# Folding of the product tiles in the quad rounds, moved from a GpSimd add to accumulating DMAs, with the semaphore counts adapted

A Trainium2 kernel in raw Bass, reviewed for correctness before it was run.

## The reference

~~~python
import numpy as np
import jax
import jax.numpy as jnp
def _softmax(x, axis=-1):
    return jax.nn.softmax(x, axis=axis)
def _gelu(x):
    return jax.nn.gelu(x, approximate=True)
def _silu(x):
    return jax.nn.silu(x)
def _sigmoid(x):
    return jax.nn.sigmoid(x)
def _layernorm(x, axis=-1, eps=1e-05):
    m = jnp.mean(x, axis=axis, keepdims=True)
    v = jnp.var(x, axis=axis, keepdims=True)
    return (x - m) / jnp.sqrt(v + eps)
def _scatter_add(tgt, idx, src, axis=0):
    return tgt.at[idx].add(src)
def _segment_sum(src, seg, n):
    return jax.ops.segment_sum(src, seg, n)
kernel_name = 'mk_dlrm_tower_d1_rec_r8_2623c5'
def setup_inputs(seed: int=0):
    np.random.seed(seed)
    _w = jnp.asarray
    def _rec_inputs():
        import jax
        import jax.numpy as jnp
        _tk = jax.random.key(seed)
        dense_ctx = jax.random.normal(jax.random.fold_in(_tk, 190), (512, 16), jnp.float32)
        ids = jnp.stack([jax.random.randint(jax.random.fold_in(_tk, 200 + f), (512,), 0, v, jnp.int32) for f, v in enumerate([125000, 12500, 1000, 1000, 1000, 125000, 1250, 12500, 1250, 12500, 12500, 125000, 1000, 12500, 1250, 12500, 1250, 1000, 1250, 1250, 1250, 1250, 1250, 1250, 1000, 1250, 12500, 1000, 1000, 1000, 1250, 1250, 1000, 1000, 1000, 1000, 1000, 1000, 1250, 1250])], axis=1)
        tbl_0 = 0.05 * jax.random.normal(jax.random.fold_in(_tk, 500 + 0), (125000, 64), jnp.float32)
        tbl_1 = 0.05 * jax.random.normal(jax.random.fold_in(_tk, 500 + 1), (12500, 64), jnp.float32)
        tbl_2 = 0.05 * jax.random.normal(jax.random.fold_in(_tk, 500 + 2), (1000, 64), jnp.float32)
        tbl_3 = 0.05 * jax.random.normal(jax.random.fold_in(_tk, 500 + 3), (1000, 64), jnp.float32)
        tbl_4 = 0.05 * jax.random.normal(jax.random.fold_in(_tk, 500 + 4), (1000, 64), jnp.float32)
        tbl_5 = 0.05 * jax.random.normal(jax.random.fold_in(_tk, 500 + 5), (125000, 64), jnp.float32)
        tbl_6 = 0.05 * jax.random.normal(jax.random.fold_in(_tk, 500 + 6), (1250, 64), jnp.float32)
        tbl_7 = 0.05 * jax.random.normal(jax.random.fold_in(_tk, 500 + 7), (12500, 64), jnp.float32)
        tbl_8 = 0.05 * jax.random.normal(jax.random.fold_in(_tk, 500 + 8), (1250, 64), jnp.float32)
        tbl_9 = 0.05 * jax.random.normal(jax.random.fold_in(_tk, 500 + 9), (12500, 64), jnp.float32)
        tbl_10 = 0.05 * jax.random.normal(jax.random.fold_in(_tk, 500 + 10), (12500, 64), jnp.float32)
        tbl_11 = 0.05 * jax.random.normal(jax.random.fold_in(_tk, 500 + 11), (125000, 64), jnp.float32)
        tbl_12 = 0.05 * jax.random.normal(jax.random.fold_in(_tk, 500 + 12), (1000, 64), jnp.float32)
        tbl_13 = 0.05 * jax.random.normal(jax.random.fold_in(_tk, 500 + 13), (12500, 64), jnp.float32)
        tbl_14 = 0.05 * jax.random.normal(jax.random.fold_in(_tk, 500 + 14), (1250, 64), jnp.float32)
        tbl_15 = 0.05 * jax.random.normal(jax.random.fold_in(_tk, 500 + 15), (12500, 64), jnp.float32)
        tbl_16 = 0.05 * jax.random.normal(jax.random.fold_in(_tk, 500 + 16), (1250, 64), jnp.float32)
        tbl_17 = 0.05 * jax.random.normal(jax.random.fold_in(_tk, 500 + 17), (1000, 64), jnp.float32)
        tbl_18 = 0.05 * jax.random.normal(jax.random.fold_in(_tk, 500 + 18), (1250, 64), jnp.float32)
        tbl_19 = 0.05 * jax.random.normal(jax.random.fold_in(_tk, 500 + 19), (1250, 64), jnp.float32)
        tbl_20 = 0.05 * jax.random.normal(jax.random.fold_in(_tk, 500 + 20), (1250, 64), jnp.float32)
        tbl_21 = 0.05 * jax.random.normal(jax.random.fold_in(_tk, 500 + 21), (1250, 64), jnp.float32)
        tbl_22 = 0.05 * jax.random.normal(jax.random.fold_in(_tk, 500 + 22), (1250, 64), jnp.float32)
        tbl_23 = 0.05 * jax.random.normal(jax.random.fold_in(_tk, 500 + 23), (1250, 64), jnp.float32)
        tbl_24 = 0.05 * jax.random.normal(jax.random.fold_in(_tk, 500 + 24), (1000, 64), jnp.float32)
        tbl_25 = 0.05 * jax.random.normal(jax.random.fold_in(_tk, 500 + 25), (1250, 64), jnp.float32)
        tbl_26 = 0.05 * jax.random.normal(jax.random.fold_in(_tk, 500 + 26), (12500, 64), jnp.float32)
        tbl_27 = 0.05 * jax.random.normal(jax.random.fold_in(_tk, 500 + 27), (1000, 64), jnp.float32)
        tbl_28 = 0.05 * jax.random.normal(jax.random.fold_in(_tk, 500 + 28), (1000, 64), jnp.float32)
        tbl_29 = 0.05 * jax.random.normal(jax.random.fold_in(_tk, 500 + 29), (1000, 64), jnp.float32)
        tbl_30 = 0.05 * jax.random.normal(jax.random.fold_in(_tk, 500 + 30), (1250, 64), jnp.float32)
        tbl_31 = 0.05 * jax.random.normal(jax.random.fold_in(_tk, 500 + 31), (1250, 64), jnp.float32)
        tbl_32 = 0.05 * jax.random.normal(jax.random.fold_in(_tk, 500 + 32), (1000, 64), jnp.float32)
        tbl_33 = 0.05 * jax.random.normal(jax.random.fold_in(_tk, 500 + 33), (1000, 64), jnp.float32)
        tbl_34 = 0.05 * jax.random.normal(jax.random.fold_in(_tk, 500 + 34), (1000, 64), jnp.float32)
        tbl_35 = 0.05 * jax.random.normal(jax.random.fold_in(_tk, 500 + 35), (1000, 64), jnp.float32)
        tbl_36 = 0.05 * jax.random.normal(jax.random.fold_in(_tk, 500 + 36), (1000, 64), jnp.float32)
        tbl_37 = 0.05 * jax.random.normal(jax.random.fold_in(_tk, 500 + 37), (1000, 64), jnp.float32)
        tbl_38 = 0.05 * jax.random.normal(jax.random.fold_in(_tk, 500 + 38), (1250, 64), jnp.float32)
        tbl_39 = 0.05 * jax.random.normal(jax.random.fold_in(_tk, 500 + 39), (1250, 64), jnp.float32)
        _rk = jax.random.fold_in(_tk, 7)
        W_top1 = 0.0354441 * jax.random.normal(jax.random.fold_in(_tk, 801), (796, 512), jnp.float32)
        W_top2 = 0.0441942 * jax.random.normal(jax.random.fold_in(_tk, 802), (512, 256), jnp.float32)
        W_top3 = 0.0625 * jax.random.normal(jax.random.fold_in(_tk, 803), (256, 1), jnp.float32)
        b_top1 = jnp.zeros((512,), jnp.float32)
        b_top2 = jnp.zeros((256,), jnp.float32)
        return (dense_ctx, ids, tbl_0, tbl_1, tbl_2, tbl_3, tbl_4, tbl_5, tbl_6, tbl_7, tbl_8, tbl_9, tbl_10, tbl_11, tbl_12, tbl_13, tbl_14, tbl_15, tbl_16, tbl_17, tbl_18, tbl_19, tbl_20, tbl_21, tbl_22, tbl_23, tbl_24, tbl_25, tbl_26, tbl_27, tbl_28, tbl_29, tbl_30, tbl_31, tbl_32, tbl_33, tbl_34, tbl_35, tbl_36, tbl_37, tbl_38, tbl_39, W_top1, b_top1, W_top2, b_top2, W_top3)
    dense_ctx, ids, tbl_0, tbl_1, tbl_2, tbl_3, tbl_4, tbl_5, tbl_6, tbl_7, tbl_8, tbl_9, tbl_10, tbl_11, tbl_12, tbl_13, tbl_14, tbl_15, tbl_16, tbl_17, tbl_18, tbl_19, tbl_20, tbl_21, tbl_22, tbl_23, tbl_24, tbl_25, tbl_26, tbl_27, tbl_28, tbl_29, tbl_30, tbl_31, tbl_32, tbl_33, tbl_34, tbl_35, tbl_36, tbl_37, tbl_38, tbl_39, W_top1, b_top1, W_top2, b_top2, W_top3 = _rec_inputs()
    def _L0_rec_setup():
        import jax, jax.numpy as jnp
        import numpy as np
        def _pair_indices(num_fields):
            i_idx, j_idx = np.triu_indices(num_fields, k=1)
            return (jnp.asarray(i_idx), jnp.asarray(j_idx))
        key = jax.random.key(seed)
        k1, k2 = jax.random.split(key)
        B, F, D = (256, 40, 64)
        P = F * (F - 1) // 2
        x = jax.random.normal(k1, (B, F, D), dtype=jnp.float32)
        W = jax.random.normal(k2, (P, D, D), dtype=jnp.float32) * (1.0 / np.sqrt(D))
        return {'x': x, 'W': W}
    _L0_rec_all = _L0_rec_setup()
    _L0_rec_in = {k: v for k, v in _L0_rec_all.items() if k in ('W',)}
    del _L0_rec_all
    return {'dense_ctx': dense_ctx, 'ids': ids, 'tbl_0': tbl_0, 'tbl_1': tbl_1, 'tbl_2': tbl_2, 'tbl_3': tbl_3, 'tbl_4': tbl_4, 'tbl_5': tbl_5, 'tbl_6': tbl_6, 'tbl_7': tbl_7, 'tbl_8': tbl_8, 'tbl_9': tbl_9, 'tbl_10': tbl_10, 'tbl_11': tbl_11, 'tbl_12': tbl_12, 'tbl_13': tbl_13, 'tbl_14': tbl_14, 'tbl_15': tbl_15, 'tbl_16': tbl_16, 'tbl_17': tbl_17, 'tbl_18': tbl_18, 'tbl_19': tbl_19, 'tbl_20': tbl_20, 'tbl_21': tbl_21, 'tbl_22': tbl_22, 'tbl_23': tbl_23, 'tbl_24': tbl_24, 'tbl_25': tbl_25, 'tbl_26': tbl_26, 'tbl_27': tbl_27, 'tbl_28': tbl_28, 'tbl_29': tbl_29, 'tbl_30': tbl_30, 'tbl_31': tbl_31, 'tbl_32': tbl_32, 'tbl_33': tbl_33, 'tbl_34': tbl_34, 'tbl_35': tbl_35, 'tbl_36': tbl_36, 'tbl_37': tbl_37, 'tbl_38': tbl_38, 'tbl_39': tbl_39, 'W_top1': W_top1, 'b_top1': b_top1, 'W_top2': W_top2, 'b_top2': b_top2, 'W_top3': W_top3, 'L0_rec_W': _L0_rec_in['W']}
def reference(dense_ctx, ids, tbl_0, tbl_1, tbl_2, tbl_3, tbl_4, tbl_5, tbl_6, tbl_7, tbl_8, tbl_9, tbl_10, tbl_11, tbl_12, tbl_13, tbl_14, tbl_15, tbl_16, tbl_17, tbl_18, tbl_19, tbl_20, tbl_21, tbl_22, tbl_23, tbl_24, tbl_25, tbl_26, tbl_27, tbl_28, tbl_29, tbl_30, tbl_31, tbl_32, tbl_33, tbl_34, tbl_35, tbl_36, tbl_37, tbl_38, tbl_39, W_top1, b_top1, W_top2, b_top2, W_top3, L0_rec_W):
    import jax
    import jax.numpy as jnp
    def _L0_rec_ref(x, W):
        import jax, jax.numpy as jnp
        import numpy as np
        def _pair_indices(num_fields):
            i_idx, j_idx = np.triu_indices(num_fields, k=1)
            return (jnp.asarray(i_idx), jnp.asarray(j_idx))
        B, F, D = x.shape
        i_idx, j_idx = _pair_indices(F)
        vi = x[:, i_idx, :]
        vj = x[:, j_idx, :]
        viW = jnp.einsum('bpd,pde->bpe', vi, W)
        out = jnp.einsum('bpe,bpe->bp', viW, vj)
        return out
    e = jnp.stack([tbl_0[ids[:, 0]], tbl_1[ids[:, 1]], tbl_2[ids[:, 2]], tbl_3[ids[:, 3]], tbl_4[ids[:, 4]], tbl_5[ids[:, 5]], tbl_6[ids[:, 6]], tbl_7[ids[:, 7]], tbl_8[ids[:, 8]], tbl_9[ids[:, 9]], tbl_10[ids[:, 10]], tbl_11[ids[:, 11]], tbl_12[ids[:, 12]], tbl_13[ids[:, 13]], tbl_14[ids[:, 14]], tbl_15[ids[:, 15]], tbl_16[ids[:, 16]], tbl_17[ids[:, 17]], tbl_18[ids[:, 18]], tbl_19[ids[:, 19]], tbl_20[ids[:, 20]], tbl_21[ids[:, 21]], tbl_22[ids[:, 22]], tbl_23[ids[:, 23]], tbl_24[ids[:, 24]], tbl_25[ids[:, 25]], tbl_26[ids[:, 26]], tbl_27[ids[:, 27]], tbl_28[ids[:, 28]], tbl_29[ids[:, 29]], tbl_30[ids[:, 30]], tbl_31[ids[:, 31]], tbl_32[ids[:, 32]], tbl_33[ids[:, 33]], tbl_34[ids[:, 34]], tbl_35[ids[:, 35]], tbl_36[ids[:, 36]], tbl_37[ids[:, 37]], tbl_38[ids[:, 38]], tbl_39[ids[:, 39]]], axis=1)
    z = _L0_rec_ref(e, L0_rec_W)
    z = z.reshape(z.shape[0], -1)
    h = jnp.concatenate([z, dense_ctx], axis=1)
    h = jnp.maximum(h @ W_top1 + b_top1, 0.0)
    h = jnp.maximum(h @ W_top2 + b_top2, 0.0)
    y = h @ W_top3
    return y
_drawn_inputs = setup_inputs
def setup_inputs(seed=0):
    import zlib
    import numpy as np
    out = dict(_drawn_inputs(seed))
    spreads = {'b_top1': (0.0, 0.1), 'b_top2': (0.0, 0.1)}
    factors = {}
    for name, (base, spread) in spreads.items():
        noise = np.random.default_rng([zlib.crc32(name.encode()), seed]).standard_normal(out[name].shape)
        drawn = base * np.exp(spread * noise) if base else spread * noise
        out[name] = jnp.asarray(drawn.astype(out[name].dtype))
    for name, factor in factors.items():
        out[name] = (out[name] * factor).astype(out[name].dtype)
    return out
~~~

## The kernel before

This version passed the check below.

~~~python
from contextlib import ExitStack
import concourse.bass as bass
from concourse import mybir
F32 = mybir.dt.float32
I32 = mybir.dt.int32
ALU = mybir.AluOpType
ACT = mybir.ActivationFunctionType
ROWS = 128
BANK = 512
FIELDS = 40
DIM = 64
BATCH = 512
DENSE = 16
CHUNKS = BATCH // ROWS
UNITS = FIELDS // 2
QUAD = 32
ROUND = 4
DUO_SLOTS = 3
PROD_ROUNDS = 4
PROD_SLOTS = PROD_ROUNDS * ROUND
LAG = 2
GATHER_SLOTS = 4
W_SLOTS = 8
PAIRED = 12
QUADS = (UNITS - PAIRED) // 2
BLOCK_ROUNDS = QUAD // 4
DENSE_AT = 104
GATHERS_A_ROUND = 2
def pair_index(i, j):
    return i * FIELDS - i * (i + 1) // 2 + (j - i - 1)
HOT_FIELDS = [2, 3, 4, 12]
HOT_UNITS = len(HOT_FIELDS) // 2
LANES = 125
HOT_SLOTS = 3
FIELD_ORDER = HOT_FIELDS + [f for f in range(FIELDS) if f not in HOT_FIELDS]
def fields_of(u):
    return FIELD_ORDER[2 * u], FIELD_ORDER[2 * u + 1]
class Plan:
    def __init__(self):
        pairs = []
        for u in range(PAIRED):
            pairs += [("pair", k, u) for k in range(u)]
            if u % 2:
                pairs.append(("own", u - 1, u))
        assert len(pairs) % ROUND == 0
        self.rounds = [pairs[i:i + ROUND] for i in range(0, len(pairs), ROUND)]
        self.quad_start = []
        inside = []
        for c in range(QUADS):
            u = PAIRED + 2 * c
            self.quad_start.append(len(self.rounds))
            inside += [("pair", u, u + 1), ("own", u, u + 1)]
            if len(inside) == ROUND:
                self.rounds.append(inside)
                inside = []
            for k in range(0, u, 2):
                self.rounds.append([("low", k, c), ("low", k + 1, c), ("high", k, c), ("high", k + 1, c)])
        assert not inside
        self.duos = [d for r in self.rounds for d in r]
        self.blocks = -(-len(self.rounds) // BLOCK_ROUNDS)
        self.tail_rows = 4 * (len(self.rounds) - BLOCK_ROUNDS * (self.blocks - 1))
        self.first_shared = self.quad_start[1] - 2
        left = CHUNKS * 2 * (UNITS - PAIRED - 4)
        self.added = []
        for r in range(self.first_shared, len(self.rounds)):
            left -= GATHERS_A_ROUND
            if self.is_quad(r) and (left <= 0 or r % 2 == 0):
                self.added.append(r)
    def is_quad(self, r):
        return self.rounds[r][0][0] == "low"
    def first_round(self, u):
        if u >= PAIRED:
            return self.quad_start[(u - PAIRED) // 2]
        return next(d for d, duo in enumerate(self.duos) if u in duo[1:]) // ROUND
    def transposed_at(self, u):
        if u >= PAIRED:
            return ROUND * (self.first_round(u) - 2 + u % 2)
        return next(d for d, duo in enumerate(self.duos) if u in duo[1:])
    def tile_pairs(self, d, half):
        kind, k, c = self.duos[d]
        if kind == "own":
            a, b = fields_of(c if half else k)
            return ((b, a, slice(0, DIM)), None) if half else (None, (a, b, slice(0, DIM)))
        i = fields_of(k)[half]
        if kind == "pair":
            return tuple((i, j, slice(0, DIM)) for j in fields_of(c))
        part = slice(0, DIM // 2) if kind == "low" else slice(DIM // 2, DIM)
        u = PAIRED + 2 * c
        return tuple((i, j, part) for j in fields_of(u) + fields_of(u + 1))
    def place(self, d, half):
        r, n = divmod(d, ROUND)
        row = 4 * (r % BLOCK_ROUNDS)
        if not self.is_quad(r):
            row += 2 * (n // 2)
        return r // BLOCK_ROUNDS, 2 * (n % 2) + half, row
def dlrm_tower(nc, ids, hot_ids, lane_rows, tables, w1_in, w2_in, head_in, dense_in, w_in, identity, selector, out):
    plan = Plan()
    NBLK = plan.blocks
    H1 = w1_in.shape[2]
    H2 = w2_in.shape[2]
    M1, M2 = H1 // ROWS, H2 // ROWS
    TAIL_K = DENSE_AT + DENSE
    with ExitStack() as ctx:
        def sb(name, shape, dt=F32):
            return ctx.enter_context(nc.sbuf_tensor(name, shape, dt))
        def psum(name, shape):
            return ctx.enter_context(nc.psum_tensor(name, shape, F32))
        def sem(name):
            return ctx.enter_context(nc.semaphore(name))
        ids_sb = sb("ids_sb", [ROWS, CHUNKS, FIELDS], I32)
        ident = sb("ident", [ROWS, ROWS])
        select = sb("select", [ROWS, 2, 2 * QUAD])
        per_lane = lane_rows.shape[1]
        hot_ids_sb = sb("hot_ids_sb", [LANES, HOT_UNITS, 2, BATCH], I32)
        lane_rows_sb = sb("lane_rows_sb", [LANES, per_lane])
        hot_tables = sb("hot_tables", [LANES, HOT_UNITS, 2, per_lane * DIM])
        hot = sb("hot", [LANES, HOT_SLOTS, 2, BATCH])
        gathered = sb("gathered", [ROWS, GATHER_SLOTS, CHUNKS, 2 * DIM])
        x = sb("x", [ROWS, UNITS, BATCH])
        x_quad = sb("x_quad", [ROWS, 2 * QUADS, BATCH])
        w = sb("w", [ROWS, W_SLOTS, ROUND, ROWS])
        prod = sb("prod", [ROWS, PROD_SLOTS, 2, BATCH])
        zT = sb("zT", [ROWS, NBLK, BATCH])
        w1 = sb("w1", [ROWS, NBLK, H1])
        w2 = sb("w2", [ROWS, M1, H2])
        head = sb("head", [ROWS, M1 + 2 * M2])
        y_row = sb("y_row", [1, BATCH])
        h1 = [prod[:, m // 2, m % 2, :] for m in range(M1)]
        h2 = [prod[:, M1 // 2 + m // 2, m % 2, :] for m in range(M2)]
        b1, b2, w3 = head[:, 0:M1], head[:, M1:M1 + M2], head[:, M1 + M2:M1 + 2 * M2]
        y_ps = psum("y_ps", [ROWS, DUO_SLOTS, 2, BANK])
        z_ps = psum("z_ps", [ROWS, BANK])
        t_ps = psum("t_ps", [ROWS, BANK])
        h1_ps = [t_ps[:, :], y_ps[:, 0, 0, :], y_ps[:, 0, 1, :], y_ps[:, 1, 0, :]]
        h2_ps = [y_ps[:, 1, 1, :], y_ps[:, 2, 0, :]]
        out_ps = y_ps[0:1, 2, 1, :]
        assert M1 == len(h1_ps) and M2 == len(h2_ps)
        ids_loaded = sem("ids_loaded")
        ident_loaded = sem("ident_loaded")
        select_loaded = sem("select_loaded")
        head_loaded = sem("head_loaded")
        w1_loaded = sem("w1_loaded")
        dense_loaded = sem("dense_loaded")
        lane_rows_loaded = sem("lane_rows_loaded")
        hot_ids_loaded = [sem(f"hot_ids_loaded{u}") for u in range(HOT_UNITS)]
        hot_tables_loaded = [sem(f"hot_tables_loaded{u}") for u in range(HOT_UNITS)]
        hot_ready = sem("hot_ready")
        hot_used = sem("hot_used")
        w_loaded = [sem(f"w_loaded{s}") for s in range(W_SLOTS)]
        unit_gathered = [sem(f"unit_gathered{s}") for s in range(GATHER_SLOTS)]
        unit_transposed = sem("unit_transposed")
        x_ready = sem("x_ready")
        quad_ready = sem("quad_ready")
        y_ready = sem("y_ready")
        prod_ready = sem("prod_ready")
        added = sem("added")
        summed = sem("summed")
        z_saved = sem("z_saved")
        tail_saved = sem("tail_saved")
        h1_summed = sem("h1_summed")
        h1_ready = sem("h1_ready")
        h2_summed = sem("h2_summed")
        h2_ready = sem("h2_ready")
        out_summed = sem("out_summed")
        out_ready = sem("out_ready")
        out_stored = sem("out_stored")
        block = ctx.enter_context(nc.Block())
        @block.sync
        def _(sp):
            sp.dma_start(ids_sb[:, :, :], ids).then_inc(ids_loaded, 16)
            for u in range(HOT_UNITS):
                sp.dma_start(hot_ids_sb[:, u, :, :],
                             hot_ids[u:u + 1, :, :].broadcast_to([LANES, 2, BATCH])).then_inc(hot_ids_loaded[u], 16)
            sp.dma_start(ident[:, :], identity).then_inc(ident_loaded, 16)
            for r in range(len(plan.rounds)):
                slot = r % W_SLOTS
                if r == 2:
                    sp.wait_ge(x_ready, 1)
                if r >= W_SLOTS:
                    sp.wait_ge(y_ready, ROUND * (r - W_SLOTS + 1))
                sp.dma_start(w[:, slot, :, :], w_in[:, ROUND * r:ROUND * (r + 1), :]).then_inc(w_loaded[slot], 16)
            sp.wait_ge(out_ready, 1)
            sp.dma_start(out.rearrange("b o -> o b"), y_row[:, :]).then_inc(out_stored, 16)
            sp.wait_ge(out_stored, 16)
        @block.gpsimd
        def _(pool):
            pool.wait_ge(ids_loaded, 16)
            def gather(g):
                u, part = divmod(g, 2 * CHUNKS)
                s, c = divmod(part, CHUNKS)
                f = fields_of(u)[s]
                slot = u % GATHER_SLOTS
                if part == 0 and u >= HOT_UNITS + GATHER_SLOTS:
                    pool.wait_ge(unit_transposed, u - HOT_UNITS - GATHER_SLOTS + 1)
                nc.gpsimd.indirect_dma_start(
                    gathered[:, slot, c, s * DIM:(s + 1) * DIM], None, tables[f][:, :],
                    bass.IndirectOffsetOnAxis(ap=ids_sb[:, c, f:f + 1], axis=0),
                ).then_inc(unit_gathered[slot], 16)
            gathers = 2 * CHUNKS * UNITS
            g = 2 * CHUNKS * HOT_UNITS
            while g < 2 * CHUNKS * (PAIRED + 4):
                gather(g)
                g += 1
            for r in range(plan.first_shared, len(plan.rounds)):
                for _ in range(GATHERS_A_ROUND):
                    if g < gathers:
                        gather(g)
                        g += 1
                if r in plan.added:
                    for n in range(2):
                        low = (ROUND * r + n) % PROD_SLOTS
                        high = low + 2
                        pool.wait_ge(prod_ready, ROUND * r + n + 3)
                        nc.gpsimd.tensor_tensor(prod[:, low, :, :], prod[:, low, :, :], prod[:, high, :, :],
                                                ALU.add).then_inc(added, 1)
        @block.scalar
        def _(act):
            act.dma_start(lane_rows_sb[:, :], lane_rows).then_inc(lane_rows_loaded, 16)
            for u in range(HOT_UNITS):
                for s, f in enumerate(fields_of(u)):
                    act.dma_start(hot_tables[:, u, s, :],
                                  tables[f].rearrange("(p q) e -> p (q e)", q=per_lane)).then_inc(
                                      hot_tables_loaded[u], 16)
            act.dma_start(select[:, :, :], selector).then_inc(select_loaded, 16)
            act.dma_start(head[:, :], head_in).then_inc(head_loaded, 16)
            act.dma_start(zT[DENSE_AT:TAIL_K, NBLK - 1, :], dense_in).then_inc(dense_loaded, 16)
            def save_x(u):
                if u < HOT_UNITS:
                    act.wait_ge(hot_used, per_lane * (u + 1))
                else:
                    act.wait_ge(unit_transposed, u - HOT_UNITS + 1)
                nc.scalar.copy(x[:, u, :], t_ps[:, :]).then_inc(x_ready, 1)
                if u >= PAIRED:
                    act.wait_ge(x_ready, u + 1)
                    for s in range(2):
                        for h in range(2):
                            n = 2 * (u % 2) + s
                            last = nc.scalar.copy(x_quad[n * QUAD:(n + 1) * QUAD, u - PAIRED - u % 2 + h, :],
                                                  x[s * DIM + h * QUAD:s * DIM + (h + 1) * QUAD, u, :])
                    last.then_inc(quad_ready, 1)
            def save_z(b):
                act.wait_ge(summed, BLOCK_ROUNDS * (b + 1))
                nc.scalar.copy(zT[:, b, :], z_ps[:, :]).then_inc(z_saved, 1)
            for r in range(len(plan.rounds)):
                for d in range(ROUND * r, ROUND * (r + 1)):
                    for u in range(UNITS):
                        if plan.transposed_at(u) == d:
                            save_x(u)
                if r == 12:
                    act.dma_start(w1[:, :, :], w1_in).then_inc(w1_loaded, 16)
                    act.dma_start(w2[:, :, :], w2_in).then_inc(w1_loaded, 16)
                if (r - LAG) % BLOCK_ROUNDS == BLOCK_ROUNDS - 1 and r >= LAG:
                    save_z((r - LAG) // BLOCK_ROUNDS)
            act.wait_ge(summed, len(plan.rounds))
            nc.scalar.copy(zT[0:3 * QUAD, NBLK - 1, :], z_ps[0:3 * QUAD, :]).then_inc(z_saved, 1)
            act.wait_ge(head_loaded, 16)
            for m in range(M1):
                act.wait_ge(h1_summed, m + 1)
                nc.scalar.activation(h1[m], h1_ps[m], ACT.Relu, bias=b1[:, m:m + 1]).then_inc(h1_ready, 1)
            for m in range(M2):
                act.wait_ge(h2_summed, m + 1)
                nc.scalar.activation(h2[m], h2_ps[m], ACT.Relu, bias=b2[:, m:m + 1]).then_inc(h2_ready, 1)
            act.wait_ge(out_summed, 1)
            nc.scalar.copy(y_row[:, :], out_ps).then_inc(out_ready, 1)
        @block.vector
        def _(dve):
            dve.wait_ge(lane_rows_loaded, 16)
            for u in range(HOT_UNITS):
                dve.wait_ge(hot_ids_loaded[u], 16)
                for q in range(per_lane):
                    n = per_lane * u + q
                    if n >= HOT_SLOTS:
                        dve.wait_ge(hot_used, n - HOT_SLOTS + 1)
                    nc.vector.tensor_scalar(hot[:, n % HOT_SLOTS, :, :], hot_ids_sb[:, u, :, :],
                                            lane_rows_sb[:, q:q + 1], None, ALU.is_equal).then_inc(hot_ready, 1)
            have = {"x": 0, "quads": 0}
            for d, (kind, k, c) in enumerate(plan.duos):
                r = d // ROUND
                if kind in ("low", "high"):
                    if c >= have["quads"]:
                        have["quads"] = c + 1
                        dve.wait_ge(quad_ready, 2 * have["quads"])
                    n = 2 * c if kind == "low" else 2 * c + 1
                    factor = x_quad[:, n:n + 1, :].broadcast_to([ROWS, 2, BATCH])
                else:
                    if c >= have["x"]:
                        have["x"] = c + 1
                        dve.wait_ge(x_ready, have["x"])
                    if kind == "own":
                        factor = x[:, k:k + 2, :]
                    else:
                        factor = x[:, c:c + 1, :].broadcast_to([ROWS, 2, BATCH])
                dve.wait_ge(y_ready, d + 1)
                if d % ROUND == 0 and r >= PROD_ROUNDS:
                    dve.wait_ge(summed, r - PROD_ROUNDS + 1)
                nc.vector.tensor_tensor(prod[:, d % PROD_SLOTS, :, :], y_ps[:, d % DUO_SLOTS, :, :], factor,
                                        ALU.mult).then_inc(prod_ready, 1)
            dve.wait_ge(summed, len(plan.rounds))
            nc.vector.tensor_copy(zT[3 * QUAD:3 * QUAD + plan.tail_rows, NBLK - 1, :],
                                  z_ps[3 * QUAD:3 * QUAD + plan.tail_rows, :]).then_inc(tail_saved, 1)
        @block.tensor
        def _(pe):
            def pick_unit(u):
                pe.wait_ge(hot_tables_loaded[u], 32)
                if u:
                    pe.wait_ge(x_ready, u)
                for q in range(per_lane):
                    n = per_lane * u + q
                    pe.wait_ge(hot_ready, n + 1)
                    for s in range(2):
                        last = nc.tensor.matmul(t_ps[s * DIM:(s + 1) * DIM, :],
                                                hot_tables[:, u, s, q * DIM:(q + 1) * DIM],
                                                hot[:, n % HOT_SLOTS, s, :], start=q == 0, stop=q == per_lane - 1)
                    last.then_inc(hot_used, 1)
            def transpose_unit(u):
                turn = (u - HOT_UNITS) // GATHER_SLOTS + 1
                pe.wait_ge(unit_gathered[u % GATHER_SLOTS], 16 * 2 * CHUNKS * turn)
                pe.wait_ge(x_ready, u)
                for c in range(CHUNKS):
                    last = nc.tensor.transpose(t_ps[:, c * ROWS:(c + 1) * ROWS],
                                               gathered[:, u % GATHER_SLOTS, c, :], ident[:, :])
                last.then_inc(unit_transposed, 1)
            have = {"x": 0}
            def interact(d):
                kind, k, c = plan.duos[d]
                r = d // ROUND
                if d % ROUND == 0:
                    pe.wait_ge(w_loaded[r % W_SLOTS], 16 * (r // W_SLOTS + 1))
                need = (c if kind == "own" else k) + 1
                if need > have["x"]:
                    pe.wait_ge(x_ready, need)
                    have["x"] = need
                if d >= DUO_SLOTS:
                    pe.wait_ge(prod_ready, d - DUO_SLOTS + 1)
                for half in range(2):
                    rows = slice(half * DIM, half * DIM + DIM)
                    u = k + half if kind == "own" else k
                    last = nc.tensor.matmul(y_ps[:, d % DUO_SLOTS, half, :], w[rows, r % W_SLOTS, d % ROUND, :],
                                            x[rows, u, :], start=True, stop=True)
                last.then_inc(y_ready, 1)
            def sum_round(r):
                b, _, row = plan.place(ROUND * r, 0)
                quad = plan.is_quad(r)
                if row == 0 and b:
                    pe.wait_ge(z_saved, b)
                closes = row == QUAD - 4 or r == len(plan.rounds) - 1
                if r in plan.added:
                    pe.wait_ge(added, 2 * (plan.added.index(r) + 1))
                    duos = range(ROUND * r, ROUND * r + 2)
                else:
                    pe.wait_ge(prod_ready, ROUND * (r + 1))
                    duos = range(ROUND * r, ROUND * (r + 1))
                for d in duos:
                    for half in range(2):
                        _, q, row = plan.place(d, half)
                        last = nc.tensor.matmul(z_ps[q * QUAD:(q + 1) * QUAD, :],
                                                select[:, 1 if quad else 0, QUAD - row:2 * QUAD - row],
                                                prod[:, d % PROD_SLOTS, half, :],
                                                start=(r % BLOCK_ROUNDS == 0 and d < ROUND * r + 2),
                                                stop=closes and d >= duos[-1] - 1)
                last.then_inc(summed, 1)
            def layer1(m, blocks):
                for b in blocks:
                    rows = slice(0, TAIL_K if b == NBLK - 1 else ROWS)
                    last = nc.tensor.matmul(h1_ps[m], w1[rows, b, m * ROWS:(m + 1) * ROWS], zT[rows, b, :],
                                            start=(b == 0), stop=(b == NBLK - 1))
                return last
            pe.wait_ge(ident_loaded, 16)
            for r in range(len(plan.rounds)):
                for d in range(ROUND * r, ROUND * (r + 1)):
                    for u in range(UNITS):
                        if plan.transposed_at(u) == d:
                            if u < HOT_UNITS:
                                pick_unit(u)
                            else:
                                transpose_unit(u)
                    interact(d)
                if r == LAG:
                    pe.wait_ge(select_loaded, 16)
                if r >= LAG:
                    sum_round(r - LAG)
            sum_round(len(plan.rounds) - LAG)
            pe.wait_ge(w1_loaded, 32)
            pe.wait_ge(z_saved, NBLK - 1)
            layer1(0, range(NBLK - 1))
            for r in range(len(plan.rounds) - LAG + 1, len(plan.rounds)):
                sum_round(r)
            for m in range(1, M1):
                layer1(m, range(NBLK - 1))
            pe.wait_ge(dense_loaded, 16)
            pe.wait_ge(z_saved, NBLK)
            pe.wait_ge(tail_saved, 1)
            for m in range(M1):
                layer1(m, [NBLK - 1]).then_inc(h1_summed, 1)
            for m in range(M2):
                for k in range(M1):
                    if m == 0:
                        pe.wait_ge(h1_ready, k + 1)
                    last = nc.tensor.matmul(h2_ps[m], w2[:, k, m * ROWS:(m + 1) * ROWS], h1[k],
                                            start=(k == 0), stop=(k == M1 - 1))
                last.then_inc(h2_summed, 1)
            pe.wait_ge(head_loaded, 16)
            for k in range(M2):
                pe.wait_ge(h2_ready, k + 1)
                last = nc.tensor.matmul(out_ps, w3[:, k:k + 1], h2[k], start=(k == 0), stop=(k == M2 - 1))
            last.then_inc(out_summed, 1)
def kernel(**inputs):
    import numpy as np
    import concourse.bacc as bacc
    from concourse.bass_utils import run_bass_kernel_spmd
    plan = Plan()
    identity = np.eye(ROWS, dtype=np.float32)
    selector = np.zeros((ROWS, 2, 2 * QUAD), np.float32)
    for e in range(ROWS):
        selector[e, 0, QUAD + e // DIM] = 1.0
        selector[e, 1, QUAD + e // QUAD] = 1.0
    W = np.asarray(inputs["L0_rec_W"])
    w_rows = np.zeros((ROWS, len(plan.duos), ROWS), np.float32)
    W_top1 = np.asarray(inputs["W_top1"])
    w1_rows = np.zeros((ROWS, plan.blocks, W_top1.shape[1]), np.float32)
    for d in range(len(plan.duos)):
        for half in range(2):
            b, q, row = plan.place(d, half)
            for side, pair in enumerate(plan.tile_pairs(d, half)):
                if pair is None:
                    continue
                i, j, part = pair
                p = pair_index(min(i, j), max(i, j))
                n = part.stop - part.start
                w_rows[half * DIM:(half + 1) * DIM, d, side * n:(side + 1) * n] = (W[p] if i < j else W[p].T)[:, part]
                w1_rows[q * QUAD + row + side, b] = W_top1[p]
    pairs = FIELDS * (FIELDS - 1) // 2
    w1_rows[DENSE_AT:DENSE_AT + DENSE, plan.blocks - 1] = W_top1[pairs:]
    def by_rows(a):
        a = np.asarray(a)
        return a.reshape(-1, ROWS, a.shape[-1] if a.ndim > 1 else 1).transpose(1, 0, 2)
    w2_rows = by_rows(inputs["W_top2"])
    head = np.concatenate([by_rows(inputs[n])[:, :, 0] for n in ("b_top1", "b_top2", "W_top3")], axis=1)
    nc = bacc.Bacc("TRN2", target_bir_lowering=False, num_devices=1)
    arrays = {}
    def given(name, array):
        array = np.ascontiguousarray(array)
        arrays[name] = array
        return nc.dram_tensor(name, array.shape, mybir.dt.from_np(array.dtype), kind="ExternalInput").ap()
    hot_rows = inputs[f"tbl_{HOT_FIELDS[0]}"].shape[0]
    lane_rows = np.arange(hot_rows, dtype=np.float32).reshape(LANES, -1)
    hot_ids = np.asarray(inputs["ids"])[:, HOT_FIELDS].T.reshape(HOT_UNITS, 2, BATCH)
    tables = [given(f"in_tbl_{f}", inputs[f"tbl_{f}"]) for f in range(FIELDS)]
    ids = given("ids_rows", np.asarray(inputs["ids"]).reshape(CHUNKS, ROWS, FIELDS).transpose(1, 0, 2))
    out = nc.dram_tensor("out_0", (BATCH, 1), F32, kind="ExternalOutput").ap()
    dlrm_tower(nc, ids, given("hot_ids", hot_ids), given("lane_rows", lane_rows), tables, given("w1_rows", w1_rows), given("w2_rows", w2_rows), given("head_rows", head),
               given("dense_rows", np.asarray(inputs["dense_ctx"]).T), given("w_rows", w_rows),
               given("identity", identity), given("selector", selector), out)
    r = run_bass_kernel_spmd(nc, [arrays], core_ids=[0])
    return r.results[0]["out_0"]
~~~

## The change

In the chosen quad rounds, each low product tile gets its high partner added to it before TensorE sums the round, which halves the summing matmuls. This version does that add with an accumulating SBUF-to-SBUF DMA from the GpSimd queue instead of an elementwise instruction on the GpSimd cores. Each DMA raises `added` by 16, so TensorE waits for 32 per added round instead of 2. The aim is to free GpSimd and the SBUF port it shares with VectorE.

~~~diff
--- before.py
+++ after.py
@@ -210,10 +210,10 @@
                     for n in range(2):
                         low = (ROUND * r + n) % PROD_SLOTS
                         high = low + 2
                         pool.wait_ge(prod_ready, ROUND * r + n + 3)
-                        nc.gpsimd.tensor_tensor(prod[:, low, :, :], prod[:, low, :, :], prod[:, high, :, :],
-                                                ALU.add).then_inc(added, 1)
+                        pool.dma_start(prod[:, low, :, :], prod[:, high, :, :],
+                                       accum_op=ALU.add).then_inc(added, 16)
         @block.scalar
         def _(act):
             act.dma_start(lane_rows_sb[:, :], lane_rows).then_inc(lane_rows_loaded, 16)
             for u in range(HOT_UNITS):
@@ -344,9 +344,9 @@
                 if row == 0 and b:
                     pe.wait_ge(z_saved, b)
                 closes = row == QUAD - 4 or r == len(plan.rounds) - 1
                 if r in plan.added:
-                    pe.wait_ge(added, 2 * (plan.added.index(r) + 1))
+                    pe.wait_ge(added, 32 * (plan.added.index(r) + 1))
                     duos = range(ROUND * r, ROUND * r + 2)
                 else:
                     pe.wait_ge(prod_ready, ROUND * (r + 1))
                     duos = range(ROUND * r, ROUND * (r + 1))
~~~

## The check

The check is the build for the chip, then a run in the instruction-level simulator with its race detector on. The run must end, and the outputs must be finite and agree with the reference within bounds. The ways it can end:

A. it passes
B. a data race: two accesses to the same memory (SBUF, PSUM or DRAM) that nothing orders, a PSUM bank conflict among them
C. a semaphore race: a wait that different increments can meet, or an increment or clear that is not ordered with a wait and can change what the wait sees
D. deadlock or hang: instructions wait on each other for ever, whether the build finds the cycle, the simulator stops, or the run times out
E. NaN or inf turns up in an output or on the way
F. wrong values: finite, but they differ from the reference by more than the check allows
G. a read of memory that was never written or still holds another tile's data, or an access out of bounds
H. the build refuses the kernel: no space, an operand or instruction that the hardware rules do not allow, or a check of the builder such as low-precision accumulation
I. the chip stops the program with an error

## The review, before the run

**Which rounds are affected.** The 12 paired units give 72 duos, which is 18 rounds. The quads then start at rounds 18, 24, 32 and 40, and there are 50 rounds in all. `first_shared` is 22 and `left` starts at 32, reaching 0 at round 37. `plan.added` is therefore 22, 26, 28, 30, 32, 34, 36, 37, 38, 39, 41 to 49: 19 rounds and 38 DMAs.

**Totals.** 38 × 16 = 608, and the last wait is 32 × 19 = 608. No wait asks for more than arrives.

**Operands.** `prod[:, low, :, :]` and `prod[:, high, :, :]` are both [128, 2, 512] fp32, contiguous within a partition, 1024 elements. The Trainium skill page "DMA: Bandwidth & Descriptors" ties accumulation to the GpSimd queue, which is the queue used. Low slots are 4k and 4k+1 and high slots are +2, so source and destination never overlap. Some doubt remains about the builder's acceptance of `accum_op`.

**Input to the DMA.** `pool.wait_ge(prod_ready, ROUND * r + n + 3)` covers duos 4r+n and 4r+n+2, because VectorE increments in order. Safe.

**Reuse of `prod`.** VectorE overwrites a slot four rounds later, behind `dve.wait_ge(summed, r - PROD_ROUNDS + 1)`. `summed` follows TensorE's wait on `added`. The `h1` and `h2` aliases of `prod` are written after `h1_summed`, later still. All of this holds only if the `added` wait really proves that those two DMAs landed.

**The wait on `added`.** This place deserves the least trust. The old add ran on one engine whose completions came in order, so a count named particular instructions. A DMA is different. The skill's DMA page says that DMAs from one queue do not complete in issue order. It also says that two in flight on one semaphore can satisfy a wait between them, so each in-flight slot needs its own semaphore.

The question is whether a later round's DMA can be issued before TensorE passes the earlier wait. TensorE runs `sum_round(r - LAG)` after all four `interact` calls of round r, so `sum_round(26)` comes after `interact(115)`, the last duo of round 28.

- **Rounds 22 and 26.** The DMA of round 26 needs `prod_ready` 107, hence duo 106. TensorE issues that duo after `sum_round(23)`, so the wait for 32 has already passed. Ordered.
- **Rounds 26 and 28.** The DMAs of round 28 need `prod_ready` 115 and 116, from duos 114 and 115. Both are issued before `sum_round(26)`. GpSimd itself has no wait on `added`.

So while TensorE waits for `added >= 64`, four DMAs may be in flight with 32 already counted. Any 32 of their 64 increments meet the wait. A mixture of partial counts can release TensorE while a round 26 tile is still being accumulated.

From round 36 on, added rounds are mostly consecutive. The DMAs of rounds 37, 38 and 39 can all precede `sum_round(37)`, so six DMAs share one counter.

The VectorE throttle does not close this. Round r' waits only for `summed >= r'-3`, which proves rounds up to r'-4.

**Other DMA semaphores.** The kernel's other reused DMA semaphores avoid this pattern. `w_loaded` and `unit_gathered` have one semaphore per slot, and a slot is refilled only behind `y_ready` or `unit_transposed`. `hot_tables_loaded` and `w1_loaded` are awaited at their full total. `added` is the only one with increments beyond a pending wait.

**Deadlock.** The GpSimd waits and gathers are as before, and all needed increments come. No cycle found.

**PSUM and numerics.** Banks, start and stop flags and selector columns are unchanged. One fp32 add per element is the same sum. No read of unwritten memory found.

If the detector took the GpSimd queue as completing in order, the kernel would pass in simulation. If it looked only at memory, the report would be a data race on `prod` instead.

Chances: A 17%, B 8%, C 63%, D 2%, E 1%, F 2%, G 1%, H 5%, I 1%.
Forecast: C.

## The result

The version failed with a semaphore race.

~~~text
SemaphoreRace: Pool (I-554) increments semaphore 130:added from 64 to 80 and is not ordered after PE (I-2062)'s wait for it >= 64, which can be met by Pool (I-538) (incremented it to 48), Pool (I-540) (incremented it to 64) and also by Pool (I-540) (incremented it to 64) and this update: on hardware the wait may pass after either.
~~~

## The repair

A later version passed the same check. Against the failing version:

~~~diff
--- before.py
+++ after.py
@@ -190,6 +190,9 @@
                 s, c = divmod(part, CHUNKS)
                 f = fields_of(u)[s]
                 slot = u % GATHER_SLOTS
+                if part == 0 and u > HOT_UNITS:
+                    before = (u - 1 - HOT_UNITS) // GATHER_SLOTS + 1
+                    pool.wait_ge(unit_gathered[(u - 1) % GATHER_SLOTS], 16 * 2 * CHUNKS * before)
                 if part == 0 and u >= HOT_UNITS + GATHER_SLOTS:
                     pool.wait_ge(unit_transposed, u - HOT_UNITS - GATHER_SLOTS + 1)
                 nc.gpsimd.indirect_dma_start(
@@ -211,8 +214,8 @@
                         low = (ROUND * r + n) % PROD_SLOTS
                         high = low + 2
                         pool.wait_ge(prod_ready, ROUND * r + n + 3)
-                        pool.dma_start(prod[:, low, :, :], prod[:, high, :, :],
-                                       accum_op=ALU.add).then_inc(added, 16)
+                        nc.gpsimd.tensor_tensor(prod[:, low, :, :], prod[:, low, :, :], prod[:, high, :, :],
+                                                ALU.add).then_inc(added, 1)
         @block.scalar
         def _(act):
             act.dma_start(lane_rows_sb[:, :], lane_rows).then_inc(lane_rows_loaded, 16)
@@ -345,7 +348,7 @@
                     pe.wait_ge(z_saved, b)
                 closes = row == QUAD - 4 or r == len(plan.rounds) - 1
                 if r in plan.added:
-                    pe.wait_ge(added, 32 * (plan.added.index(r) + 1))
+                    pe.wait_ge(added, 2 * (plan.added.index(r) + 1))
                     duos = range(ROUND * r, ROUND * r + 2)
                 else:
                     pe.wait_ge(prod_ready, ROUND * (r + 1))
~~~

## Which parts matter

Each of these was run through the same check:

- only the part of the repair at lines 193 to 193 (from `if part == 0 and u >= HOT_UNITS + GATHER_SLOTS:`) of the failing version: failed with a semaphore race, as before
- only the part of the repair at lines 214 to 215 (from `pool.dma_start(prod[:, low, :, :], prod[:, high, :, :],`) of the failing version: deadlocked ("DeadlockException: Deadlock detected! / simulate(): machine quiescent with 35 timeline(s) still parked — deadlock: /   core 0 I-1069: parked on SemWait { wait: SyncWait { sync_type: semaphore, id: 128, ant_name: Some("y_ready"), wait_mode: sem_ge_imm, wait_value: Some(101), wait_reg: None }, receive_overhead_ns: 11 }")
- only the part of the repair at lines 348 to 348 (from `pe.wait_ge(added, 32 * (plan.added.index(r) + 1))`) of the failing version: failed with a semaphore race ("SemaphoreRace: PE (I-1977) waits for semaphore $130 added >= 2, which can be met by Pool (I-509) (incremented it to 16) and also by Pool (I-511) (incremented it to 32): on hardware the wait may pass after either.")
- the repair without its part at lines 193 to 193 (from `if part == 0 and u >= HOT_UNITS + GATHER_SLOTS:`) of the failing version: passed the check
- the repair without its part at lines 214 to 215 (from `pool.dma_start(prod[:, low, :, :], prod[:, high, :, :],`) of the failing version: failed with a semaphore race ("SemaphoreRace: PE (I-1994) waits for semaphore $130 added >= 2, which can be met by Pool (I-523) (incremented it to 16) and also by Pool (I-525) (incremented it to 32): on hardware the wait may pass after either.")
- the repair without its part at lines 348 to 348 (from `pe.wait_ge(added, 32 * (plan.added.index(r) + 1))`) of the failing version: deadlocked ("DeadlockException: Deadlock detected! / simulate(): machine quiescent with 35 timeline(s) still parked — deadlock: /   core 0 I-1086: parked on SemWait { wait: SyncWait { sync_type: semaphore, id: 128, ant_name: Some("y_ready"), wait_mode: sem_ge_imm, wait_value: Some(101), wait_reg: None }, receive_overhead_ns: 11 }")

## Why

The fault lies in `pool.dma_start(..., accum_op=ALU.add).then_inc(added, 16)` together with `pe.wait_ge(added, 32 * (plan.added.index(r) + 1))`. All 38 accumulating DMAs raise one semaphore, and GpSimd never waits on `added`. A later round's DMAs can therefore be in flight while TensorE still waits for an earlier round's count.

The added rounds begin 22, 26, 28, with two DMAs each, so `added` rises as follows:

- Round 22: 0→16→32.
- Round 26: 32→48→64.
- Round 28: 64→80→96.

The wait for 64 has index 1, so it belongs to `sum_round(26)`. The increments "to 48" and "to 64" (I-538, I-540) are the third and fourth, the DMAs of round 26. The update "from 64 to 80" (I-554) is the fifth, the first DMA of round 28.

That fifth DMA waits for `prod_ready` 4·28 + 0 + 3 = 115, which VectorE gives after duo 114. TensorE issues `interact(114)` and `interact(115)` in trip r = 28 and only then calls `sum_round(26)`. Nothing puts the fifth DMA after the wait.

With 32 already counted, another 32 can come from the two DMAs of round 26. It can also come from the second of these and the first of round 28, which is the alternative the tool prints. With a mixture of partial counts, the first accumulate of round 26 may be unfinished when TensorE reads its tile.

The wait for 32 is not open in this way. Round 26's first DMA needs `prod_ready` 107, hence duo 106, which TensorE issues after `sum_round(22)`.

The repair has two necessary halves, and together they restore the earlier fold:

- **The add goes back to `nc.gpsimd.tensor_tensor(...)` with an increment of 1.** Its completions come in program order, so each count names particular adds. This cures the fault.
- **The wait goes back to `2 * (plan.added.index(r) + 1)`.** It must match the new increments.

The part runs confirm that neither half works alone. With only the wait changed, DMA increments to 16 and to 32 can each meet `added >= 2`, which is a semaphore race.

With only the instruction changed, the run deadlocks. In TensorE's code, `sum_round(22)` follows `interact(99)` and precedes `interact(100)`, and it waits for `added >= 32`. GpSimd has added 2 and then waits for `prod_ready` 107. VectorE is parked on `y_ready` 101, which `interact(100)` would give, so TensorE, GpSimd and VectorE wait in a ring.

The new wait on `unit_gathered` in `gather` has nothing to do with the fault. Alone it leaves the same race, and the repair without it passed.

A repair that keeps the DMAs seems possible (not run): four semaphores chosen by `r % PROD_ROUNDS`, each counted at 32 per use. Reuse would be ordered, because round r's products already wait for `summed >= r - 3`, which follows the `added` wait of round r − 4.

The evidence does not settle whether the accumulating DMA would otherwise give right values in this check. The printed runs with DMAs in place all stop at a semaphore race.

## On a chip

Yes, it could do harm: TensorE could sum a low tile before its accumulate had landed, giving finite but wrong sums with no error. This rests on the Trainium skill's page "DMA: Bandwidth & Descriptors", which says that DMAs from one queue are not ordered in completion and reports stale data on trn2 when two in flight shared a semaphore. This kernel on a chip was not run.

## The review in hindsight

The review was right, and it named the very rounds behind the counts in the tool's message. The deciding step was to refuse matching totals (608 against 608) as proof and to ask "whether a later round's DMA can be issued before TensorE passes the earlier wait". It then placed `sum_round(26)` after `interact(115)` and the round 28 DMAs behind `prod_ready` 115 and 116. That left four DMAs and 64 increments competing for 32.

Its finding that rounds 22 and 26 are ordered also fits: the tool complains about the wait for 64, not the one for 32. Its check of `summed >= r'-3` rightly showed that the `prod` reuse throttle comes too late to help.

The 5% left for a build refusal of `accum_op` was settled by the run, which got as far as the race detector. No real flaw is visible.

## What to carry to other kernels

When an engine instruction is replaced by a DMA, rescaling the increments and waits may not be enough: a cumulative count on one semaphore may have relied on completions in order, and DMAs do not give that. For every wait, list the DMAs that can be issued before it passes; if any raises the same semaphore for a later turn, give each in-flight slot its own semaphore, order the DMAs on the issuing side, or wait for the full total of all that can be in flight. Change increment and wait together, since either half alone failed here, one with a race and one with a deadlock.
